# A change to a kernel

A Trainium2 kernel in raw Bass. Each change is traced through the code before it is run; then its result is given, and at the end why.

## The inputs

From the reference program:

~~~python
kernel_name = 'mk_xattn_ffn_d1_seqx_r2_0e7031'
~~~

The reference program's inputs, by name, type and shape:

~~~text
x: float32 [16, 256, 512]
ctx_1024: float32 [16, 256, 512]
L0_xattn_wq: float32 [512, 512]
L0_xattn_wk: float32 [512, 512]
L0_xattn_wv: float32 [512, 512]
L0_xattn_wo_w: float32 [512, 512]
L0_xattn_wo_b: float32 [512]
L0_ffn_W_in: float32 [512, 2048]
L0_ffn_b_in: float32 [2048]
L0_ffn_W_out: float32 [2048, 512]
L0_ffn_b_out: float32 [512]
~~~

## The kernel

This version passes the check below. Parts that the changes do not touch are left out, as marked.

~~~python
from contextlib import ExitStack
import numpy as np
import concourse.bass as bass
from concourse import mybir
ACT = mybir.ActivationFunctionType
ALU = mybir.AluOpType
AX_X = mybir.AxisListType.X
F32 = mybir.dt.float32
F32R = mybir.dt.float32r
BF16 = mybir.dt.bfloat16
F16 = mybir.dt.float16
I32 = mybir.dt.int32
ABSMAX = bass.bass_isa.ReduceOp.absmax
P = 128
NB, S, D = 16, 256, 512
H, DK = 16, 32
FF = 2048
TOK = NB * S
KC = D // P
NC4 = H // KC
WINDOW = 128
STACK = P // DK
MROW = 3 * DK
SLOTS = 8
HOT = DK + NC4 - 1
FC = FF // P
TT = 512
NT = TOK // TT
SUB = TT // P
KEPT = 2
SPILT = NT - KEPT
EPS = 1e-5
SCORE_SCALE = float(np.sqrt(DK))
CONSTS = 3
TABLES = 6
QMIN = 1e-8
MAGIC = 1.5 * 2.0 ** 23
NEG = float(np.finfo(np.float32).min)
LOADS = 8
RSQRT_SEED = float(0x5F3759DF)
LN_ST = 7
LN_SC = 14
def folded(a, axis):
    return np.concatenate(np.split(a, 2, axis)[:1] + [np.flip(np.split(a, 2, axis)[1], axis)], axis)
def constants():
    half = D // 2
# ... lines 47 to 55 left out
    hot = np.tile((np.arange(HOT) % NC4 == NC4 - 1).astype(np.float32), (P, 1))
# ... lines 57 to 62 left out
def build(nc, t):
# ... lines 64 to 66 left out
    x1_d = nc.dram_tensor("x1_scratch", [TOK, D], F32, kind="Internal").ap()
# ... lines 68 to 70 left out
    hid_d = nc.dram_tensor("hidden_scratch", [SPILT * FC, P, TT], F32, kind="Internal").ap()
    win_rows = t["winT"].rearrange("(j p) d -> j p d", p=P)
    wout_rows = t["wout"].rearrange("(j p) d -> j p d", p=P)
    with ExitStack() as ctx:
        def sem(name):
            return ctx.enter_context(nc.semaphore(name))
        def sb(name, shape, dt=F32, where=ctx):
            return where.enter_context(nc.sbuf_tensor(name, shape, dt))
# ... lines 79 to 147 left out
        wout_man = sb("wout_man", [P, FC], F32, pb)
        wp_s = sb("wp_s", [P, 2, 4], F32, pb)
        h_int = sb("h_int", [P, 4, TT], F32, pb)
        g_hi = sb("g_hi", [P, 4, TT], F16, pb)
        g_lo = sb("g_lo", [P, 4, TT], F16, pb)
        o_out = sb("o_out", [P, 2, D], F32, pb)
        pb.close()
        bank = [ctx.enter_context(nc.psum_tensor(f"bank{i}", [P, 512], F32)) for i in range(8)]
        ring = bank[0:2]
        third = [bank[i] for i in (0, 1, 3, 0, 1, 3, 0, 1, 0, 1, 4, 0, 1, 4, 0, 1)]
        before = [max([m for m in range(n) if third[m] is third[n]], default=None) for n in range(H)]
        kv_bank = bank[2:4]
        q_bank = bank[4:6]
        pv_bank = bank[6:8]
        den_bank = q_bank[1]
        c_in, ident_in, b_out_in = sem("c_in"), sem("ident_in"), sem("b_out_in")
        w_in = {n: sem("in_" + n) for n in ("wk", "wq", "wv", "wo")}
        w_hi_done, w_lo_done, const_done, sel_done = sem("w_hi_done"), sem("w_lo_done"), sem("const_done"), sem("sel_done")
        ctx_in, xln_in, xres_in, win_in, x1_out = (sem(n) for n in ("ctx_in", "xln_in", "xres_in", "win_in", "x1_out"))
# ... lines 167 to 170 left out
        c_hi, c_lo = sem("c_hi"), sem("c_lo")
        v_mm, o_mm, v_done = sem("v_mm"), sem("o_mm"), sem("v_done")
        qk_mm = {n: sem(n + "_mm") for n in ("q", "k")}
        rope_step = {n: sem(f"rope_{n}_step") for n in ("q", "k")}
        hi_done = {n: sem(n + "_hi_done") for n in ("q", "k")}
        lo_done = {n: sem(n + "_lo_done") for n in ("q", "k")}
# ... lines 177 to 179 left out
        st_mm, exp_done, p_ready, pv_mm = sem("st_mm"), sem("exp_done"), sem("p_ready"), sem("pv_mm")
        den_mm, den_done, share_mm, oT_out, onorm = (sem(n) for n in ("den_mm", "den_done", "share_mm", "oT_out", "onorm"))
        xres_b, res_done = sem("xres_b"), sem("res_done")
        wq_chain, wt_mm, wt_done = sem("wq_chain"), sem("wt_mm"), sem("wt_done")
# ... lines 184 to 199 left out
        ROPE_OPS = 6
        WQ_OPS = 7
        WO_OPS = 8
        AHEAD = 2
        LN2_OPS = 6
        MAX_COPIES = 2
        STAGED = 16 * (STACK - 1)
        STACKS = {"k": k_st, "q": q_st}
        def steps(e, step):
            step(0, 0, False, False, True, True)
            step(1, 1, False, True, True, True)
            with e.Fori(1, NB // 2 - 1) as i:
                step(2 * i, 0, True, True, True, True)
                step(2 * i + 1, 1, True, True, True, True)
            step(NB - 2, 0, True, True, True, False)
            step(NB - 1, 1, True, True, False, False)
        def wait(e, s, value):
            if isinstance(value, int) and value <= 0:
                return
            e.wait_ge(s, value)
        def chain(e, s, base, separate=False):
            n = [0]
            def link(ins):
                n[0] += 1
                ins.then_inc(s, 1)
                e.wait_ge(s, base + n[0])
                if separate:
                    apart(e)
            link.count = n
            return link
        def rsqrt_seed(dve, link, v, r):
            link(dve.tensor_scalar(r.bitcast(I32), v.bitcast(I32), 1, None, ALU.logical_shift_right))
            link(dve.tensor_scalar(r.bitcast(I32), r.bitcast(I32), -1.0, RSQRT_SEED, ALU.mult, ALU.add))
        def rsqrt(e, link, v, r, tmp):
            for _ in range(3):
                link(e.tensor_tensor(tmp, r, r, ALU.mult))
                yield
                link(e.tensor_tensor(tmp, tmp, v, ALU.mult))
                yield
                link(e.tensor_scalar(tmp, tmp, -0.5, 1.5, ALU.mult, ALU.add))
                yield
                link(e.tensor_tensor(r, r, tmp, ALU.mult))
                yield
        def apart(e):
            e.sem_inc(passed, 1)
# ... lines 245 to 251 left out
        def _(sp):
            def load_ctx(j):
                wait(sp, c_lo, KC * j)
                sp.dma_start(ctx_raw[:], ctx_cols[:, :, bass.ds(j * S, S)]).then_inc(ctx_in, 16)
            def load_xln(j):
                wait(sp, xt_mm, 2 * j)
                sp.dma_start(x_ln[:], x_rows[bass.ds(j, 1)].rearrange("o p s d -> p (o s) d")).then_inc(xln_in, 16)
            def load_xres(j):
                wait(sp, x1_out, 16 * j)
                apart(sp)
                wait(sp, y2_done, 2 * j)
                sp.dma_start(x_res[:], x_rows[bass.ds(j, 1)].rearrange("o p s d -> p (o s) d")).then_inc(xres_in, 16)
            def store_x1(j):
                sp.wait_ge(res_done, 2 * j + 2)
                sp.dma_start(x1_rows[bass.ds(j, 1)].rearrange("o p s d -> p (o s) d"), x_res[:]).then_inc(x1_out, 16)
            def load_win(j):
                wait(sp, wq_chain, WQ_OPS * j)
                sp.dma_start(w_raw[:], win_rows[bass.ds(j, 1)].rearrange("o p d -> p (o d)")).then_inc(win_in, 16)
            def stack_group(n, j, i):
                rows = slice(DK * i, DK * (i + 1))
                if i == 0:
                    sp.wait_ge(lo_done[n], KC * (j + 1))
                    apart(sp)
                wait(sp, st_mm, H * (j - 1) + KC * (i + 1))
                for r, part in enumerate({"k": (part_hi, part_lo, part_hi), "q": (part_hi, part_hi, part_lo)}[n]):
                    sp.dma_start(STACKS[n][DK * r:DK * (r + 1), KC * i:KC * (i + 1)].bitcast(F32),
                                 part[n][rows].bitcast(F32)).then_inc(stacked[n][i], 16)
            def stack_max(b):
                sp.wait_ge(mT_done, MAX_COPIES * (b + 1))
                for i in range(1, NC4):
                    sp.dma_start(q_st[MROW:P, KC * i:KC * (i + 1)].bitcast(F32),
                                 q_st[MROW:P, 0:KC].bitcast(F32)).then_inc(max_stacked[i - 1], 16)
            def load_xq(n, par):
                wait(sp, qt_mm, n - 1)
                sp.dma_start(xq[:, par], x1_tiles[bass.ds(n, 1)].rearrange("o p u d -> p (o u) d")).then_inc(b_in_sem[par], 16)
# ... lines 287 to 310 left out
            load_ctx(2)
            def step(b, has_o, has_proj, has_xt, has_next):
                if has_o:
                    load_xres(b - 1)
                if has_xt:
                    load_xln(b + 2)
                stack_max(b)
                if has_proj:
                    stack_group("k", b + 1, 0)
                    stack_group("k", b + 1, 1)
                    stack_group("q", b + 1, 0)
                    stack_group("q", b + 1, 1)
                    load_win(b + 1)
                if has_next:
                    load_ctx(b + 3)
                if has_proj:
                    stack_group("k", b + 1, 2)
                    stack_group("q", b + 1, 2)
                    stack_group("k", b + 1, 3)
                    stack_group("q", b + 1, 3)
                if has_o:
                    store_x1(b - 1)
# ... lines 333 to 348 left out
            def load_wout(j, par):
                wait(sp, wo_chain, WO_OPS * (j - 1))
                sp.dma_start(wo_raw[:, par], wout_rows[bass.ds(j, 1)].rearrange("o p d -> p (o d)")).then_inc(wo_raw_in[par], 16)
            def store_hidden(n):
                for f in range(FC):
                    sp.wait_ge(gelu_done, FC * n + f + 1)
                    sp.dma_start(hid_d[bass.ds(FC * n + f, 1)].rearrange("o p t -> p (o t)"), h_ring[:, f % 4]).then_inc(h_out[f % 4], 16)
            def tile_b(n, par, spilt, more):
                load_wout(2 * n, 0)
                load_wout(2 * n + 1, 1)
                if spilt:
                    store_hidden(n)
                if more:
                    load_xq(n + 2, par)
# ... lines 363 to 369 left out
            def load_xc(i, par, tile):
                wait(sp, qt_mm, NT)
                wait(sp, y_done, SUB * (i - 1))
                sp.dma_start(xq[:, par], x1_tiles[bass.ds(tile, 1)].rearrange("o p u d -> p (o u) d")).then_inc(xc_in[par], 16)
            def store_y(i, u, tile):
                sp.wait_ge(y_done, SUB * i + u + 1)
                sp.dma_start(out_tiles[tile, :, u], o_out[:, u % 2]).then_inc(y_out[u % 2], 16)
            def load_hidden(n, f):
                sp.dma_start(h_ring[:, f % LOADS], hid_d[FC * n + f]).then_inc(h_in[f % LOADS], 16)
            def tile_of(i):
                return SPILT + i if i < KEPT else i - KEPT
# ... lines 381 to 402 left out
        def _(pe):
            def split3(out, lhs, rhs, first, last):
                (l_hi, l_lo), (r_hi, r_lo) = lhs, rhs
                pe.matmul(out, l_hi, r_hi, start=first, stop=False)
                pe.matmul(out, l_hi, r_lo, start=False, stop=False)
                return pe.matmul(out, l_lo, r_hi, start=False, stop=last)
            def x_transposes(j, s):
                if s == 0:
                    pe.wait_ge(ln1_norm, 2 * j + 2)
                    wait(pe, wt_done, j - 1)
                    wait(pe, den_done, j - 1)
                    wait(pe, rope_step["q"], ROPE_OPS * j)
                for c in range(KC):
                    mm = pe.transpose(q_bank[s][:, c * P:(c + 1) * P], x_ln[:, s, c * P:(c + 1) * P], ident[:])
                mm.then_inc(xt_mm, 1)
            def shares(j):
                for half in range(2):
                    if half == 0:
                        pe.wait_ge(den_done, j + 1)
                    pe.wait_ge(oT_out, 2 * j + half + 1)
                    for a in range(2):
                        mm = pe.matmul(pv_bank[half][:, a * S:(a + 1) * S], pick[:, 2 * half + a], den_r, start=True, stop=True)
                    mm.then_inc(share_mm, 1)
            def v_tile(j, s, chunks=range(KC)):
                if chunks[0] == 0:
                    pe.wait_ge(rope_step["k"], ROPE_OPS * (j + 1))
                for c in chunks:
                    tok = slice(s * P, (s + 1) * P)
                    mm = split3(kv_bank[s][:], (cT_hi[:, c, tok], cT_lo[:, c, tok]),
                                (w_hi["wv"][:, c], w_lo["wv"][:, c]), c == 0, c == KC - 1)
                if chunks[-1] == KC - 1:
                    mm.then_inc(v_mm, 1)
            def qk_tile(j, which, half):
                src = (t_hi, t_lo) if which == "q" else (cT_hi, cT_lo)
                if which == "k":
                    if half == 0:
                        pe.wait_ge(c_hi, j + 1)
                        pe.wait_ge(c_lo, KC * (j + 1))
                    wait(pe, res_done, 2 * (j - 2) + half - 1)
                elif half == 0:
                    pe.wait_ge(xt_hi, 2 * j + 2)
                    pe.wait_ge(xt_lo, 2 * j + 2)
                dst = (kv_bank if which == "k" else q_bank)[half]
                w = "w" + which
                for a in range(2):
                    e = slice((2 * half + a) * P, (2 * half + a + 1) * P)
                    for c in range(KC):
                        mm = split3(dst[:, a * S:(a + 1) * S], (w_hi[w][:, c, e], w_lo[w][:, c, e]),
                                    (src[0][:, c], src[1][:, c]), c == 0, c == KC - 1)
                mm.then_inc(qk_mm[which], 1)
            def o_products(j, has_proj, after):
                for s in range(2):
                    if s == 1 and after is not None:
                        pe.wait_ge(exp_done, after)
                    tok = slice(s * P, (s + 1) * P)
                    pe.wait_ge(ot_hi, 2 * j + s + 1)
                    pe.wait_ge(ot_lo, 2 * j + s + 1)
                    if s == 0:
                        pe.wait_ge(w_lo_done, 4)
                    if has_proj:
                        pe.wait_ge(v_done, 2 * (j + 2) + s + 1)
                    else:
                        pe.wait_ge(res_done, 2 * j)
                    for c in range(KC):
                        parts = ((t_hi, "hi"), (t_hi, "lo"), (t_lo, "hi"))
                        for m, (part, w) in enumerate(parts):
                            mm = pe.matmul(kv_bank[s][:], part[:, c, tok], (w_hi if w == "hi" else w_lo)["wo"][:, c],
                                           start=c == 0 and m == 0, stop=c == KC - 1 and m == 2)
                            if c == KC - 1 and m == 2:
                                mm.then_inc(o_mm, 1)
                            yield
            def scores(b, n):
                if n % KC == 0:
                    for name in ("k", "q"):
                        pe.wait_ge(stacked[name][n // KC], STAGED * (b + 1))
                if n < 2:
                    wait(pe, exp_done, H * b)
                else:
                    pe.wait_ge(max_done, 2 * (H * b + n - 1))
                for qb in range(2):
                    mm = pe.matmul(ring[n % 2][:, qb * S:(qb + 1) * S], q_st[0:MROW, n, qb * P:(qb + 1) * P],
                                   k_st[0:MROW, n], start=True, stop=True)
                mm.then_inc(s_mm, 1)
            def max_transposes(b):
                pe.wait_ge(msplit, 2 * (b + 1))
                wait(pe, onorm, 2 * b)
                for qb in range(2):
                    mm = pe.transpose(pv_bank[1][:, qb * P:(qb + 1) * P], neg_max[:, qb], ident[:])
                mm.then_inc(mT_mm, 1)
            def scores_t(b, n, has_proj):
                if n in (0, 2):
                    pe.wait_ge(mT_done, MAX_COPIES * b + n // 2 + 1)
                elif n % KC == 0:
                    pe.wait_ge(max_stacked[n // KC - 1], 16 * (b + 1))
                if n < 2:
                    pe.wait_ge(max_done, 2 * H * (b + 1))
                elif n == 2 and has_proj:
                    pe.wait_ge(v_done, 2 * (b + 2))
                elif n == 2:
                    pe.wait_ge(res_done, 2 * (b - 1))
                elif n == 10 and has_proj:
                    pe.wait_ge(rope_step["q"], ROPE_OPS * (b + 2))
                elif n == 10:
                    pe.wait_ge(wt_done, b)
                if before[n] is not None:
                    pe.wait_ge(exp_done, H * b + before[n] + 1)
                for kb in range(2):
                    mm = pe.matmul(third[n][:, kb * S:(kb + 1) * S], k_st[:, n, kb * P:(kb + 1) * P],
                                   q_st[:, n], start=True, stop=True)
                mm.then_inc(st_mm, 1)
            def weighted(b, par, i, kb):
                if kb == 0:
                    pe.wait_ge(p_ready, H * b + KC * (i + 1))
                    if i == 0:
                        pe.wait_ge(v_done, 2 * (b + 1))
                        wait(pe, onorm, 2 * b)
                    elif i == 2:
                        pe.wait_ge(mT_done, MAX_COPIES * (b + 1))
                for c in range(KC):
                    n = KC * i + c
                    mm = pe.matmul(pv_bank[i // 2][DK * c:DK * (c + 1), (i % 2) * S:(i % 2 + 1) * S],
                                   v_sb[:, par, kb, n], probs[:, n % SLOTS, kb], start=kb == 0, stop=kb == 1)
                if kb == 1:
                    mm.then_inc(pv_mm, 1)
            def denominators(b, i, kb, has_proj):
                if i == 0 and kb == 0:
                    wait(pe, den_done, b)
                    if has_proj:
                        pe.wait_ge(rope_step["q"], ROPE_OPS * (b + 2))
                one_hot = hot[:, NC4 - 1 - i:NC4 - 1 - i + DK]
                for c in range(KC):
                    n = KC * i + c
                    mm = pe.matmul(den_bank[DK * c:DK * (c + 1), 0:S], one_hot, probs[:, n % SLOTS, kb],
                                   start=i == 0 and kb == 0, stop=i == NC4 - 1 and kb == 1)
                if kb == 1:
                    mm.then_inc(den_mm, 1)
            def clump(b, par, i, has_proj):
                for kb in range(2):
                    weighted(b, par, i, kb)
                for kb in range(2):
                    denominators(b, i, kb, has_proj)
            def w_transposes(b, has_proj):
                pe.wait_ge(wq_chain, WQ_OPS * (b + 1))
                if has_proj:
                    pe.wait_ge(rope_step["q"], ROPE_OPS * (b + 2))
                else:
                    pe.wait_ge(wt_done, b)
                pe.wait_ge(exp_done, H * b + 14)
                dst = q_bank[0][:].bitcast(BF16)
                for c in range(KC):
                    mm = pe.transpose(dst[:, c * P:(c + 1) * P], w_q[:, c * P:(c + 1) * P], ident_b[:])
                mm.then_inc(wt_mm, 1)
            pe.wait_ge(ident_in, 32)
            pe.wait_ge(const_done, CONSTS)
            pe.wait_ge(w_lo_done, 1)
            qk_tile(0, "k", 0)
            x_transposes(0, 0)
# ... lines 560 to 568 left out
            LAG = 2 * KC - 1
            def step(b, par, has_c, has_o, has_proj, has_xt):
                tiles = [[] for _ in range(H // 2)]
                if has_proj:
                    tiles[0] += [lambda: qk_tile(b + 1, "k", 0)]
                    tiles[1] += [lambda: qk_tile(b + 1, "k", 1), lambda: x_transposes(b + 1, 0), lambda: x_transposes(b + 1, 1)]
                if has_o:
                    tiles[2] += [lambda: shares(b - 1)]
                if has_proj:
                    tiles[3] += [lambda: qk_tile(b + 1, "q", 0)]
                    tiles[4] += [lambda: qk_tile(b + 1, "q", 1)]
                    tiles[5] += [lambda: v_tile(b + 1, 0)]
                    tiles[6] += [lambda: v_tile(b + 1, 1, range(2))]
                    tiles[7] += [lambda: v_tile(b + 1, 1, range(2, KC))]
                for n in range(H):
                    scores(b, n)
                    if n % 2:
                        for tile in tiles[n // 2]:
                            tile()
                heavy = o_products(b - 1, has_proj, H * b + 6) if has_o else iter(())
                for _ in range(4):
                    next(heavy, None)
                max_transposes(b)
                for _ in range(2):
                    next(heavy, None)
                for n in range(H):
                    scores_t(b, n, has_proj)
                    next(heavy, None)
                    if n >= LAG and n % KC == KC - 1:
                        next(heavy, None)
                        clump(b, par, n // KC - 1, has_proj)
                assert next(heavy, "none") == "none"
                w_transposes(b, has_proj)
                clump(b, par, NC4 - 1, has_proj)
            steps(pe, step)
            shares(NB - 1)
            for _ in o_products(NB - 1, False, None):
                pass
            pe.wait_ge(res_done, 2 * NB)
            pe.drain().then_inc(a_done, 1)
            pe.wait_ge(a_done, 4)
            def q_transposes(n, par):
                for u in range(SUB):
                    pe.wait_ge(z_round, SUB * n + u + 1)
                    if u == 0:
                        wait(pe, qt_lo, KC * n)
                        wait(pe, qt_hi, KC * n)
                    for c in range(KC):
                        mm = pe.transpose(bank[4 + c][:, u * P:(u + 1) * P], xq[:, par, u, c * P:(c + 1) * P], ident[:])
                mm.then_inc(qt_mm, 1)
            def hidden_chunk(n, par, f):
                wait(pe, gelu_done, FC * n + f - 3)
                for c in range(KC):
                    if f == 0:
                        pe.wait_ge(qt_lo, KC * n + c + 1)
                    for part in (qT_hi, qT_lo):
                        mm = pe.matmul(bank[f % 4][:], win_int[:, c, f * P:(f + 1) * P], part[:, par, c],
                                       start=c == 0 and part is qT_hi, stop=c == KC - 1 and part is qT_lo)
                mm.then_inc(h_mm, 1)
            def tile_b(n, par, more):
                for f in range(FC):
                    hidden_chunk(n, par, f)
                    if f == 9 and more:
                        q_transposes(n + 1, 1 - par)
# ... lines 633 to 642 left out
            def tile_c(i, par):
                wait(pe, y_done, SUB * (i - 1))
                for f in range(FC):
                    pe.wait_ge(ghi_done, FC * i + f + 1)
                    pe.wait_ge(glo_done, FC * i + f + 1)
                    for u in range(SUB):
                        for part in (g_hi, g_lo):
                            mm = pe.matmul(bank[4 * par + u][:], part[:, f % 4, u * P:(u + 1) * P], wout_int[:, f],
                                           start=f == 0 and part is g_hi, stop=f == FC - 1 and part is g_lo)
                    mm.then_inc(y_mm, 1)
# ... lines 653 to 658 left out
        def _(act):
            def split_hi(which, j, src=roped):
                act.wait_ge(rope_step[which], ROPE_OPS * (j + 1))
                for i in range(NC4):
                    wait(act, stacked[which][i], STAGED * j)
                act.copy(part_hi[which][:], src[:]).then_inc(hi_done[which], 1)
            def ctx_hi(j):
                act.wait_ge(ctx_in, 16 * (j + 1))
                wait(act, v_mm, 2 * j)
                act.copy(cT_hi[:], ctx_raw[:]).then_inc(c_hi, 1)
            def norm1(j):
                act.wait_ge(ln1_chain, LN_SC * (j + 1))
                for s in range(2):
                    act.activation(x_ln[:, s], x_ln[:, s], ACT.Identity, bias=nmr[:, s:s + 1],
                                   scale=rstd[:, s:s + 1]).then_inc(ln1_norm, 1)
            def lead(src, s, done):
                act.copy(t_hi[:, :, s * P:(s + 1) * P], src[s][:].rearrange("p (c t) -> p c t", c=KC)).then_inc(done, 1)
            def xt_lead(j, s):
                act.wait_ge(xt_mm, 2 * j + s + 1)
                lead(q_bank, s, xt_hi)
            def oT_copy(j, half):
                act.wait_ge(pv_mm, NC4 * j + 2 * (half + 1))
                if half == 0:
                    wait(act, ot_lo, 2 * j)
                act.copy(oT[:, 2 * half:2 * half + 2].rearrange("p i t -> p (i t)"), pv_bank[half][:]).then_inc(oT_out, 1)
            def ot_lead(j, s, has_q):
                act.wait_ge(onorm, 2 * (j + 1))
                if s == 0 and has_q:
                    act.wait_ge(qk_mm["q"], 2 * (j + 3))
                tok = slice(s * P, (s + 1) * P)
                act.copy(t_hi[:, :, tok], oT[:, :, tok]).then_inc(ot_hi, 1)
            def v_copy(j, par, s):
                act.wait_ge(v_mm, 2 * j + s + 1)
                act.copy(v_sb[:, par, s], kv_bank[s][:].rearrange("p (h d) -> p h d", h=H)).then_inc(v_done, 1)
            def centre(j, s):
                act.wait_ge(ln2_chain, LN2_OPS * j + 3 * s + 2)
                if s == 0:
                    wait(act, dmax_done, 2 * j - 1)
                act.activation(rt[:, s].rearrange("p c t -> p (c t)"), x_res[:, s], ACT.Identity, bias=mv[:, 1, s, 0:1], scale=-1.0).then_inc(y2_done, 1)
            def max_copy(b, i, c=slice(0, KC)):
                act.wait_ge(mT_mm, b + 1)
                act.copy(q_st[MROW:P, KC * i + c.start:KC * i + c.stop, :],
                         pv_bank[1][MROW:P, 0:S].rearrange("p (o t) -> p o t", o=1).to_broadcast([P - MROW, c.stop - c.start, S])).then_inc(mT_done, 1)
            def softmax_exp(b, n):
                act.wait_ge(st_mm, H * b + n + 1)
                if n % KC == 0:
                    wait(act, den_mm, NC4 * b + n // KC - 1)
                act.activation(probs[:, n % SLOTS].rearrange("p k q -> p (k q)"), third[n][:], ACT.Exp,
                               scale=SCORE_SCALE).then_inc(exp_done, 1)
            def weight_hi(n):
                act.wait_ge(w_in[n], 16)
                act.copy(w_hi[n][:], weight_stage[n]).then_inc(w_hi_done, 1)
# ... lines 711 to 719 left out
            weight_hi("wo")
            split_hi("k", 0, oT)
            split_hi("q", 0)
            v_copy(0, 0, 0)
            v_copy(0, 0, 1)
            ctx_hi(1)
            def step(b, par, has_c, has_o, has_proj, has_xt):
                if has_proj:
                    norm1(b + 1)
                if has_c:
                    centre(b - 2, 1)
                if has_proj:
                    xt_lead(b + 1, 0)
                    xt_lead(b + 1, 1)
                if has_proj:
                    split_hi("k", b + 1)
                if has_o:
                    ot_lead(b - 1, 0, has_proj)
                    ot_lead(b - 1, 1, has_proj)
                if has_proj:
                    v_copy(b + 1, 1 - par, 0)
                    v_copy(b + 1, 1 - par, 1)
                max_copy(b, 0, slice(0, 2))
                max_copy(b, 0, slice(2, KC))
                for n in range(H):
                    softmax_exp(b, n)
                    if n == 4 and has_proj:
                        split_hi("q", b + 1)
                    if n == 8 and has_xt:
                        ctx_hi(b + 2)
                    if n == 14:
                        oT_copy(b, 0)
                        if has_o:
                            centre(b - 1, 0)
                oT_copy(b, 1)
                act.wait_ge(wt_mm, b + 1)
                act.copy(win_int[:, :, bass.ds(b * P, P)],
                         q_bank[0][:].bitcast(BF16)[:, 0:D].rearrange("p (c f) -> p c f", c=KC)).then_inc(wt_done, 1)
            steps(act, step)
            centre(NB - 2, 1)
            ot_lead(NB - 1, 0, False)
            ot_lead(NB - 1, 1, False)
            centre(NB - 1, 0)
            centre(NB - 1, 1)
            act.wait_ge(y2_done, 2 * NB)
            act.drain().then_inc(a_done, 1)
            act.wait_ge(a_done, 4)
            act.wait_ge(bset, 7)
            def scale_tile(n, par):
                act.wait_ge(b_in_sem[par], 8 * n + (16 if par == 0 else 8))
                for u in range(SUB):
                    col = bass.ds(SUB * n + u, 1)
                    act.activation(xq[:, par, u], xq[:, par, u], ACT.Identity, bias=x_b[:, col],
                                   scale=x_a[:, col]).then_inc(z_done, 1)
            def lead(n, par):
                act.wait_ge(qt_mm, n + 1)
                for c in range(KC):
                    act.copy(qT_hi[:, par, c], bank[4 + c][:]).then_inc(qt_hi, 1)
            def tile_b(n, par, spilt, more):
                for f in range(FC):
# ... lines 780 to 806 left out
            def lead_c(i, f):
                act.wait_ge(g_done, FC * i + f + 1)
                if f >= 4:
                    act.wait_ge(y_mm, FC * i + f - 3)
                else:
                    wait(act, y_mm, FC * i + f - 3)
                act.copy(g_hi[:, f % 4], h_int[:, f % 4]).then_inc(ghi_done, 1)
            def scale_c(i, f, src, spilt):
                if spilt:
                    act.wait_ge(h_in[f % LOADS], 16 * (FC // LOADS) * src + 16 * (f // LOADS) + 16)
                wait(act, glo_done, FC * i + f - 3)
                wait(act, ghi_done, FC * i + f - 3)
                chunk = h_ring[:, f % LOADS] if spilt else h_kept[:, FC * src + f]
                act.activation(h_int[:, f % 4], chunk, ACT.Identity, bias=magic_c[:], scale=tiny[:, 5:6]).then_inc(hint_done, 1)
            def tile_c(i, src, spilt, following):
                for f in range(FC):
                    if f + AHEAD < FC:
                        scale_c(i, f + AHEAD, src, spilt)
                    elif following:
                        scale_c(i + 1, f + AHEAD - FC, *following)
                    lead_c(i, f)
# ... lines 828 to 835 left out
        def _(dve):
            def moments(link, src, which, s):
                link(dve.bn_stats(bn[:, which, s], src[:, s]))
                apart(dve)
                link(dve.bn_aggr(mv[:, which, s], bn[:, which, s]))
            def ln1_moments(j):
                dve.wait_ge(xln_in, 16 * (j + 1))
                wait(dve, ln1_chain, LN_SC * j)
                link = chain(dve, ln1_moment, LN_ST * j)
                moments(link, x_ln, 0, 0)
                moments(link, x_ln, 0, 1)
                wait(dve, ln1_norm, 2 * j)
                apart(dve)
                link(dve.tensor_scalar(veps[:], mv[:, 0, :, 1], EPS, None, ALU.add))
                rsqrt_seed(dve, link, veps[:], rstd[:])
                assert link.count[0] == LN_ST
            def ln2_moments(j, s):
                dve.wait_ge(res_done, 2 * j + s + 1)
                link = chain(dve, ln2_chain, LN2_OPS * j + 3 * s)
                moments(link, x_res, 1, s)
                link(dve.tensor_copy(ln2_mv[:, bass.ds(2 * j + s, 1)], mv[:, 1, s:s + 1]))
            def largest(j, s):
                dve.wait_ge(y2_done, 2 * j + s + 1)
                dve.tensor_reduce(dmax[:, bass.ds(2 * j + s, 1)], rt[:, s].rearrange("p c t -> p (c t)"), AX_X, ALU.max,
                                  apply_absolute_value=True).then_inc(dmax_done, 1)
            def residual(j, s):
                dve.wait_ge(o_mm, 2 * j + s + 1)
                if s == 0:
                    dve.wait_ge(xres_b, 2 * (j + 1))
                dve.tensor_tensor(x_res[:, s], kv_bank[s][:], x_res[:, s], ALU.add).then_inc(res_done, 1)
            def row_maxima(b, n):
                dve.wait_ge(s_mm, H * b + n + 1)
                apart(dve)
                for qb in range(2):
                    sc = ring[n % 2][:, qb * S:(qb + 1) * S]
                    dve.tensor_tensor_reduce(sc, sc, mask[:, (1 - qb) * P:(1 - qb) * P + S], 1.0, NEG, ALU.add, ALU.max,
                                             row_max[:, qb, n:n + 1]).then_inc(max_done, 1)
            def split_max(b):
                dve.wait_ge(max_done, 2 * H * (b + 1))
                dve.tensor_scalar(neg_max[:, :, MROW:MROW + H].bitcast(F32R), row_max[:], -1.0, None, ALU.mult).then_inc(msplit, 1)
                dve.wait_ge(msplit, 2 * b + 1)
                dve.scalar_tensor_tensor(out=neg_max[:, :, MROW + H:P].bitcast(F32R), in0=row_max[:], scalar=-1.0,
                                         in1=neg_max[:, :, MROW:MROW + H], op0=ALU.mult, op1=ALU.subtract).then_inc(msplit, 1)
            def rotate(j, which, half, dst=roped, first=False):
                base = ROPE_OPS * j + 3 * half
                a, b = (z[:].rearrange("p (c s) -> p c s", c=2) for z in (q_bank if which == "q" else kv_bank))
                cos, sin = rope[:, 0], rope[:, 1]
                s = rope_step[which]
                if half == 0:
                    dve.wait_ge(qk_mm[which], 2 * (j + 1))
                    if which == "k":
                        wait(dve, lo_done["q"], KC * j)
                        wait(dve, dmax_done, 2 * (j - 2))
                    elif not first:
                        dve.wait_ge(lo_done["k"], KC * (j + 1))
                dve.tensor_tensor(rt[:, 0], a, (cos, sin)[half], ALU.mult).then_inc(s, 1)
                dve.tensor_tensor(rt[:, 1], b, (sin, cos)[half], ALU.mult).then_inc(s, 1)
                dve.wait_ge(s, base + 2)
                dve.tensor_tensor(dst[:, 2 * half:2 * half + 2], rt[:, 0], rt[:, 1],
                                  (ALU.subtract, ALU.add)[half]).then_inc(s, 1)
                dve.wait_ge(s, base + 3)
            def rest(src, s, lead, count, done):
                dve.wait_ge(lead, count)
                tok = slice(s * P, (s + 1) * P)
                dve.tensor_tensor(t_lo[:, :, tok], src[s][:].rearrange("p (c t) -> p c t", c=KC),
                                  t_hi[:, :, tok].bitcast(F32), ALU.subtract).then_inc(done, 1)
            def xt_rest(j, s):
                rest(q_bank, s, xt_hi, 2 * j + s + 1, xt_lo)
            def invert(b):
                dve.wait_ge(den_mm, NC4 * (b + 1))
                wait(dve, share_mm, 2 * b)
                dve.reciprocal(den_r, den_bank[:, 0:S]).then_inc(den_done, 1)
            def normalise(b, half):
                dve.wait_ge(share_mm, 2 * b + half + 1)
                part = oT[:, 2 * half:2 * half + 2].rearrange("p i t -> p (i t)")
                dve.tensor_tensor(part, part, pv_bank[half][:], ALU.mult).then_inc(onorm, 1)
            def quantise_win(b):
                dve.wait_ge(win_in, 16 * (b + 1))
                link = chain(dve, wq_chain, WQ_OPS * b)
                link(dve.tensor_reduce(w_s[:, 0:1], w_raw[:], AX_X, ALU.max, apply_absolute_value=True))
                link(dve.tensor_scalar(w_s[:, 1:2], w_s[:, 0:1], QMIN, None, ALU.max))
                link(dve.reciprocal(w_s[:, 2:3], w_s[:, 1:2]))
                link(dve.tensor_scalar(w_s[:, 3:4], w_s[:, 2:3], 127.0, None, ALU.mult))
                link(dve.tensor_scalar(w_raw[:], w_raw[:], w_s[:, 3:4], MAGIC, ALU.mult, ALU.add))
                wait(dve, wt_mm, b)
                link(dve.tensor_scalar(w_q[:], w_raw[:], MAGIC, None, ALU.subtract))
                link(dve.tensor_copy(win_amax[:, bass.ds(b, 1)], w_s[:, 1:2]))
                assert link.count[0] == WQ_OPS
# ... lines 924 to 929 left out
            def weight_lo(i, n):
                dve.wait_ge(w_hi_done, i + 1)
                dve.tensor_tensor(w_lo[n][:], weight_stage[n], w_hi[n][:].bitcast(F32), ALU.subtract).then_inc(w_lo_done, 1)
            def ctx_rest(c):
                if c == 0:
                    dve.wait_ge(c_hi, 1)
                dve.tensor_tensor(cT_lo[:, c], ctx_raw[:, c], cT_hi[:, c].bitcast(F32), ALU.subtract).then_inc(c_lo, 1)
# ... lines 937 to 946 left out
            rotate(0, "q", 0, roped, True)
            rotate(0, "q", 1, roped, True)
            ln1_moments(1)
            weight_lo(3, "wo")
            def step(b, par, has_c, has_o, has_proj, has_xt):
                between = {p: [] for p in range(H // 2)}
                if has_o:
                    between[0] += [lambda: invert(b - 1)]
                    between[5] += [lambda: normalise(b - 1, 0), lambda: normalise(b - 1, 1)]
                if has_c:
                    between[1] += [lambda: ln2_moments(b - 2, 1)]
                    between[2] += [lambda: largest(b - 2, 1)]
                if has_proj:
                    between[2] += [lambda: xt_rest(b + 1, 0), lambda: xt_rest(b + 1, 1)]
                    between[3] += [lambda: rotate(b + 1, "k", 0)]
                    between[4] += [lambda: rotate(b + 1, "k", 1)]
                for n in range(H):
                    row_maxima(b, n)
                    if n % 2:
                        for work in between[n // 2]:
                            work()
                split_max(b)
                if has_proj:
                    rotate(b + 1, "q", 0)
                    rotate(b + 1, "q", 1)
                quantise_win(b)
                if has_xt:
                    ln1_moments(b + 2)
                if has_o:
                    residual(b - 1, 0)
                    ln2_moments(b - 1, 0)
                    largest(b - 1, 0)
                    residual(b - 1, 1)
            steps(dve, step)
            def ot_rest(j, s):
                dve.wait_ge(ot_hi, 2 * j + s + 1)
                tok = slice(s * P, (s + 1) * P)
                dve.tensor_tensor(t_lo[:, :, tok], oT[:, :, tok], t_hi[:, :, tok].bitcast(F32), ALU.subtract).then_inc(ot_lo, 1)
            ln2_moments(NB - 2, 1)
            invert(NB - 1)
            largest(NB - 2, 1)
            normalise(NB - 1, 0)
            normalise(NB - 1, 1)
            ot_rest(NB - 1, 0)
            ot_rest(NB - 1, 1)
            residual(NB - 1, 0)
            ln2_moments(NB - 1, 0)
            largest(NB - 1, 0)
            residual(NB - 1, 1)
            ln2_moments(NB - 1, 1)
            link = chain(dve, ln2_end, 0)
            link(dve.tensor_scalar(veps2, ln2_mv[:, :, 1], EPS, None, ALU.add))
            rsqrt_seed(dve, link, veps2, ln2_r[:])
            largest(NB - 1, 1)
            for _ in range(3):
                link(dve.tensor_tensor(nt_t2, ln2_r[:], ln2_r[:], ALU.mult))
# ... lines 1003 to 1020 left out
            def round_tile(n, par):
                for u in range(SUB):
                    dve.wait_ge(z_done, SUB * n + u + 1)
                    dve.tensor_scalar(xq[:, par, u], xq[:, par, u], MAGIC, MAGIC, ALU.add, ALU.subtract).then_inc(z_round, 1)
            def rest(n, par):
                for c in range(KC):
                    dve.wait_ge(qt_hi, KC * n + c + 1)
                    dve.tensor_tensor(qT_lo[:, par, c], bank[4 + c][:], qT_hi[:, par, c], ALU.subtract).then_inc(qt_lo, 1)
            def quantise_wout(j, par):
                link = chain(dve, wo_chain, WO_OPS * j)
                col = bass.ds(j, 1)
                s = wp_s[:, par]
                dve.wait_ge(wo_raw_in[par], 8 * j + (16 if par == 0 else 8))
                link(dve.tensor_reduce(s[:, 0:1], wo_raw[:, par], AX_X, ALU.max, apply_absolute_value=True))
                link(dve.tensor_scalar(s[:, 1:2], s[:, 0:1], QMIN, None, ALU.max))
# ... lines 1036 to 1077 left out
            def integers(i, f):
                dve.wait_ge(hint_done, FC * i + f + 1)
                dve.tensor_scalar(h_int[:, f % 4], h_int[:, f % 4], MAGIC, wout_man[:, f:f + 1],
                                  ALU.subtract, ALU.mult).then_inc(g_done, 1)
            def result(i, par, u):
                if u == 0:
                    dve.wait_ge(y_mm, FC * (i + 1))
                    dve.wait_ge(xc_b, SUB * (i + 1))
                if u < 2:
                    wait(dve, y_out[u], 32 * i)
                else:
                    dve.wait_ge(y_out[u % 2], 32 * i + 16)
                dve.scalar_tensor_tensor(out=o_out[:, u % 2], in0=bank[4 * par + u][:], scalar=tiny[:, 6:7],
                                         in1=xq[:, par, u], op0=ALU.mult, op1=ALU.add).then_inc(y_done, 1)
            def tile_c(i, par, has_last, has_next):
                for f in range(FC):
                    if f + 1 < FC:
                        integers(i, f + 1)
                    elif has_next:
                        integers(i + 1, 0)
                    dve.wait_ge(ghi_done, FC * i + f + 1)
                    dve.tensor_tensor(g_lo[:, f % 4], h_int[:, f % 4], g_hi[:, f % 4], ALU.subtract).then_inc(glo_done, 1)
                    if f in (2, 4, 6, 8) and has_last:
                        result(i - 1, 1 - par, f // 2 - 1)
# ... lines 1102 to 1112 left out
        def _(pool):
            def split_lo(which, j, quarter, src=roped):
                c = quarter
                if quarter == 0:
                    pool.wait_ge(hi_done[which], j + 1)
                pool.tensor_tensor(part_lo[which][:, c], src[:, c], part_hi[which][:, c].bitcast(F32), ALU.subtract).then_inc(lo_done[which], 1)
            def ctx_lo(j, quarter):
                c = quarter
                if quarter == 0:
                    pool.wait_ge(c_hi, j + 1)
                pool.tensor_tensor(cT_lo[:, c], ctx_raw[:, c], cT_hi[:, c].bitcast(F32), ALU.subtract).then_inc(c_lo, 1)
            def ot_rest(j, s):
                pool.wait_ge(ot_hi, 2 * j + s + 1)
                tok = slice(s * P, (s + 1) * P)
                pool.tensor_tensor(t_lo[:, :, tok], oT[:, :, tok], t_hi[:, :, tok].bitcast(F32), ALU.subtract).then_inc(ot_lo, 1)
            def bias_x(j):
                pool.wait_ge(xres_in, 16 * (j + 1))
                for s in range(2):
                    pool.tensor_tensor(x_res[:, s], x_res[:, s], wo_b[:], ALU.add).then_inc(xres_b, 1)
            def ln1_scale(j):
                pool.wait_ge(ln1_moment, LN_ST * (j + 1))
                link = chain(pool, ln1_chain, LN_SC * j, separate=True)
                apart(pool)
                for _ in rsqrt(pool, link, veps[:], rstd[:], nt_t[:]):
                    yield
                link(pool.tensor_tensor(nmr[:], mv[:, 0, :, 0], rstd[:], ALU.mult))
                yield
                link(pool.tensor_scalar(nmr[:], nmr[:], -1.0, None, ALU.mult))
                assert link.count[0] == LN_SC
                yield
            def band(b, n):
                pool.wait_ge(exp_done, H * b + n + 1)
                apart(pool)
                far = probs[:, n % SLOTS].rearrange("p k q -> p (k q)")[:, P:3 * P].rearrange("p (o q) -> p o q", o=2)
                pool.affine_select(out=far, in_=far, compare_op=ALU.is_ge, fill=0.0, base=1 - P,
                                   pattern=[[0, 2], [1, P]], channel_multiplier=1).then_inc(p_ready, 1)
# ... lines 1149 to 1153 left out
            for c in range(KC):
                ctx_lo(1, c)
            def step(b, par, has_c, has_o, has_proj, has_xt):
                if has_proj:
                    for _ in ln1_scale(b + 1):
                        pass
                if has_o:
                    bias_x(b - 1)
                if has_proj:
                    for c in range(KC):
                        split_lo("k", b + 1, c)
                if has_o:
                    ot_rest(b - 1, 0)
                    ot_rest(b - 1, 1)
                for n in range(H):
                    band(b, n)
                    if 4 <= n < 8 and has_proj:
                        split_lo("q", b + 1, n - 4)
                    if n in (8, 9, 10, 11) and has_xt:
                        ctx_lo(b + 2, n - 8)
# ... lines 1174 to 1183 left out
            def bias_tile(i, par):
                pool.wait_ge(xc_in[par], 8 * i + (16 if par == 0 else 8))
                for u in range(SUB):
                    pool.tensor_tensor(xq[:, par, u], xq[:, par, u], b_out[:], ALU.add).then_inc(xc_b, 1)
# ... lines 1188 to 1190 left out
_WEIGHTS = {"wq": "L0_xattn_wq", "wk": "L0_xattn_wk", "wv": "L0_xattn_wv", "wo": "L0_xattn_wo_w"}
def kernel(**inputs):
# ... lines 1193 to 1200 left out
    arrays["wo_b"] = np.tile(a["L0_xattn_wo_b"], (P, 1))
# ... lines 1202 to 1204 left out
    arrays["b_out"] = np.tile(a["L0_ffn_b_out"], (P, 1))
# ... lines 1206 to 1208 left out
    t = {n: nc.dram_tensor("in_" + n, v.shape, mybir.dt.from_np(v.dtype), kind="ExternalInput").ap()
         for n, v in arrays.items()}
    t["out"] = nc.dram_tensor("out_0", (TOK, D), F32, kind="ExternalOutput").ap()
# ... lines 1212 to 1215 left out
~~~

## The check

Each version is built for the chip and then run in the instruction-level simulator with its race detector on. The run must end, and the outputs must be finite and agree with the reference within bounds. A version can fail by a data race, a semaphore race, a deadlock, NaN or inf, wrong values, a read of memory that it has not written, or a refusal by the build. The simulator fills memory that was never written with NaN and refuses most reads of bytes that still belong to an earlier tile. The race detector takes semaphore waits and drains, with what follows from them, as order. Queue order serves between TensorE's matmuls and transposes, except in the row-tile case below; on another engine it does not order a compute instruction's write after an earlier compute instruction's read, whatever the distance. It also counts as data races, when nothing orders them, two engines on one PSUM bank and 32-partition quadrant, reads included; two matmuls from different row tiles of one tiling mode into one bank and quadrant; and two Pool instructions in which different Q7 cores both read or both write the same 16 partitions, the cores being counted from each operand's start partition. A wait on an engine's compute instruction covers its earlier compute instructions. Most reads of SBUF or PSUM bytes last written under another tensor's name are refused, padding included.

## Change 1, to the kernel above

~~~diff
--- before.py
+++ after.py
@@ -154,7 +154,7 @@
         pb.close()
         bank = [ctx.enter_context(nc.psum_tensor(f"bank{i}", [P, 512], F32)) for i in range(8)]
         ring = bank[0:2]
-        third = [bank[i] for i in (0, 1, 3, 0, 1, 3, 0, 1, 0, 1, 4, 0, 1, 4, 0, 1)]
+        third = [bank[i] for i in (0, 1, 6, 0, 1, 6, 0, 1, 0, 1, 2, 0, 1, 2, 0, 1)]
         before = [max([m for m in range(n) if third[m] is third[n]], default=None) for n in range(H)]
         kv_bank = bank[2:4]
         q_bank = bank[4:6]
@@ -439,6 +439,8 @@
                         pe.wait_ge(c_hi, j + 1)
                         pe.wait_ge(c_lo, KC * (j + 1))
                     wait(pe, res_done, 2 * (j - 2) + half - 1)
+                    if half == 0:
+                        wait(pe, exp_done, H * (j - 1) - 2)
                 elif half == 0:
                     pe.wait_ge(xt_hi, 2 * j + 2)
                     pe.wait_ge(xt_lo, 2 * j + 2)
@@ -450,10 +452,8 @@
                         mm = split3(dst[:, a * S:(a + 1) * S], (w_hi[w][:, c, e], w_lo[w][:, c, e]),
                                     (src[0][:, c], src[1][:, c]), c == 0, c == KC - 1)
                 mm.then_inc(qk_mm[which], 1)
-            def o_products(j, has_proj, after):
+            def o_products(j, has_proj):
                 for s in range(2):
-                    if s == 1 and after is not None:
-                        pe.wait_ge(exp_done, after)
                     tok = slice(s * P, (s + 1) * P)
                     pe.wait_ge(ot_hi, 2 * j + s + 1)
                     pe.wait_ge(ot_lo, 2 * j + s + 1)
@@ -489,21 +489,17 @@
                 for qb in range(2):
                     mm = pe.transpose(pv_bank[1][:, qb * P:(qb + 1) * P], neg_max[:, qb], ident[:])
                 mm.then_inc(mT_mm, 1)
-            def scores_t(b, n, has_proj):
+            def scores_t(b, n, has_o):
                 if n in (0, 2):
                     pe.wait_ge(mT_done, MAX_COPIES * b + n // 2 + 1)
                 elif n % KC == 0:
                     pe.wait_ge(max_stacked[n // KC - 1], 16 * (b + 1))
                 if n < 2:
                     pe.wait_ge(max_done, 2 * H * (b + 1))
-                elif n == 2 and has_proj:
-                    pe.wait_ge(v_done, 2 * (b + 2))
-                elif n == 2:
-                    pe.wait_ge(res_done, 2 * (b - 1))
-                elif n == 10 and has_proj:
-                    pe.wait_ge(rope_step["q"], ROPE_OPS * (b + 2))
+                elif n == 10 and has_o:
+                    pe.wait_ge(res_done, 2 * (b - 1) + 1)
                 elif n == 10:
-                    pe.wait_ge(wt_done, b)
+                    pe.wait_ge(v_done, 2 * (b + 2) - 1)
                 if before[n] is not None:
                     pe.wait_ge(exp_done, H * b + before[n] + 1)
                 for kb in range(2):
@@ -516,6 +512,7 @@
                     if i == 0:
                         pe.wait_ge(v_done, 2 * (b + 1))
                         wait(pe, onorm, 2 * b)
+                        pe.wait_ge(exp_done, H * b + 6)
                     elif i == 2:
                         pe.wait_ge(mT_done, MAX_COPIES * (b + 1))
                 for c in range(KC):
@@ -547,7 +544,6 @@
                     pe.wait_ge(rope_step["q"], ROPE_OPS * (b + 2))
                 else:
                     pe.wait_ge(wt_done, b)
-                pe.wait_ge(exp_done, H * b + 14)
                 dst = q_bank[0][:].bitcast(BF16)
                 for c in range(KC):
                     mm = pe.transpose(dst[:, c * P:(c + 1) * P], w_q[:, c * P:(c + 1) * P], ident_b[:])
@@ -585,24 +581,24 @@
                     if n % 2:
                         for tile in tiles[n // 2]:
                             tile()
-                heavy = o_products(b - 1, has_proj, H * b + 6) if has_o else iter(())
-                for _ in range(4):
-                    next(heavy, None)
+                heavy = o_products(b - 1, has_proj) if has_o else iter(())
+                def some(count):
+                    for _ in range(count):
+                        next(heavy, None)
+                some(4)
                 max_transposes(b)
-                for _ in range(2):
-                    next(heavy, None)
-                for n in range(H):
-                    scores_t(b, n, has_proj)
-                    next(heavy, None)
-                    if n >= LAG and n % KC == KC - 1:
-                        next(heavy, None)
+                some(4)
+                for n, count in enumerate((1, 2, 2, 3, 1, 1, 1, 0, 1, 1, 1, 0, 1, 1, 0, 0)):
+                    scores_t(b, n, has_o)
+                    some(count)
+                    if n in (7, 11, 15):
                         clump(b, par, n // KC - 1, has_proj)
                 assert next(heavy, "none") == "none"
                 w_transposes(b, has_proj)
                 clump(b, par, NC4 - 1, has_proj)
             steps(pe, step)
             shares(NB - 1)
-            for _ in o_products(NB - 1, False, None):
+            for _ in o_products(NB - 1, False):
                 pass
             pe.wait_ge(res_done, 2 * NB)
             pe.drain().then_inc(a_done, 1)
@@ -726,8 +722,6 @@
             def step(b, par, has_c, has_o, has_proj, has_xt):
                 if has_proj:
                     norm1(b + 1)
-                if has_c:
-                    centre(b - 2, 1)
                 if has_proj:
                     xt_lead(b + 1, 0)
                     xt_lead(b + 1, 1)
@@ -747,16 +741,17 @@
                         split_hi("q", b + 1)
                     if n == 8 and has_xt:
                         ctx_hi(b + 2)
-                    if n == 14:
+                    if n == 12:
                         oT_copy(b, 0)
-                        if has_o:
-                            centre(b - 1, 0)
+                    if n == 13 and has_o:
+                        centre(b - 1, 0)
+                if has_o:
+                    centre(b - 1, 1)
                 oT_copy(b, 1)
                 act.wait_ge(wt_mm, b + 1)
                 act.copy(win_int[:, :, bass.ds(b * P, P)],
                          q_bank[0][:].bitcast(BF16)[:, 0:D].rearrange("p (c f) -> p c f", c=KC)).then_inc(wt_done, 1)
             steps(act, step)
-            centre(NB - 2, 1)
             ot_lead(NB - 1, 0, False)
             ot_lead(NB - 1, 1, False)
             centre(NB - 1, 0)
@@ -953,9 +948,6 @@
                 if has_o:
                     between[0] += [lambda: invert(b - 1)]
                     between[5] += [lambda: normalise(b - 1, 0), lambda: normalise(b - 1, 1)]
-                if has_c:
-                    between[1] += [lambda: ln2_moments(b - 2, 1)]
-                    between[2] += [lambda: largest(b - 2, 1)]
                 if has_proj:
                     between[2] += [lambda: xt_rest(b + 1, 0), lambda: xt_rest(b + 1, 1)]
                     between[3] += [lambda: rotate(b + 1, "k", 0)]
@@ -969,22 +961,24 @@
                 if has_proj:
                     rotate(b + 1, "q", 0)
                     rotate(b + 1, "q", 1)
+                if has_o:
+                    residual(b - 1, 0)
+                    ln2_moments(b - 1, 0)
                 quantise_win(b)
+                if has_o:
+                    residual(b - 1, 1)
+                    ln2_moments(b - 1, 1)
+                    largest(b - 1, 0)
                 if has_xt:
                     ln1_moments(b + 2)
                 if has_o:
-                    residual(b - 1, 0)
-                    ln2_moments(b - 1, 0)
-                    largest(b - 1, 0)
-                    residual(b - 1, 1)
+                    largest(b - 1, 1)
             steps(dve, step)
             def ot_rest(j, s):
                 dve.wait_ge(ot_hi, 2 * j + s + 1)
                 tok = slice(s * P, (s + 1) * P)
                 dve.tensor_tensor(t_lo[:, :, tok], oT[:, :, tok], t_hi[:, :, tok].bitcast(F32), ALU.subtract).then_inc(ot_lo, 1)
-            ln2_moments(NB - 2, 1)
             invert(NB - 1)
-            largest(NB - 2, 1)
             normalise(NB - 1, 0)
             normalise(NB - 1, 1)
             ot_rest(NB - 1, 0)
~~~

### Trace

1. The hunks in order.
   - `third`: banks 3 and 4 become 6 and 2. Slots 2 and 5 use bank 6 (`pv_bank[0]`); slots 10 and 13 use bank 2 (`kv_bank[0]`).
   - `qk_tile`: an extra `exp_done` wait for "k", half 0.
   - `o_products`: `after` and its wait are removed.
   - `scores_t`: takes `has_o`; the n == 2 waits go, and n == 10 waits on `res_done` or `v_done`.
   - `weighted`: adds `exp_done` H*b+6.
   - `w_transposes`: loses `exp_done` H*b+14.
   - PE `step`: product counts are redistributed.
   - ACT `step`: `centre(b - 2, 1)` becomes `centre(b - 1, 1)` at the end; `oT_copy(b, 0)` moves to n == 12 and `centre(b - 1, 0)` to n == 13. The tail loses one `centre`.
   - DVE `step` and tail: `residual`, `ln2_moments` and `largest` for s = 1 move into the same step; `residual(b - 1, 0)` goes before `quantise_win`.

2. Does the generator run out exactly? `o_products` yields 2*4*3 = 24 times. The calls are 4 + 4, then 1+2+2+3+1+1+1+0+1+1+1+0+1+1+0+0 = 16, so 24. The next call gives "none" and the assert holds. With `has_o` false, `iter(())` gives "none" too. Product 12, the last of s = 0, falls in n = 2 (8+1+2 = 11 before it); 21 are issued before `scores_t(b, 10)`. The s = 0 group in bank 2 is closed before slot 10 starts there.

3. Bank 6, slot 2. Earlier users are `shares(b-1)` and `normalise(b-1, 0)`, a DVE read. `max_transposes` has `wait(pe, onorm, 2 * b)`, and `normalise(b-1, 1)` brings `onorm` to 2b. `oT_copy(b-1, 0)` read the bank before `shares`, which waited `oT_out`. At b = 0 neither exists within the steps. Slot 5 has `before[5] = 2`, waiting exp_done 16b+3.

4. Bank 6, `weighted(b, i=0)`, called after n = 7. Is exp 5 finished? `pe.wait_ge(exp_done, H * b + 6)` says so, and `p_ready` 16b+4 alone would not reach it, although `kb == 0` waits KC*(i+1). The new line closes it. Scores use 128 contraction rows, as does `weighted`, so no different row tiles meet there. The Trainium skill's PSUM page gives `first_mm` a clear of bits over the bank on the written quadrants; the score groups in bank 6 are complete by then, so nothing is lost.

5. Bank 2, slot 10. For b = 1, `pe.wait_ge(res_done, 2 * (b - 1) + 1)` is 1, reached by `residual(0, 0)`, the DVE reader of `kv_bank[0]`. At b = 8 it is 15, reached by `residual(7, 0)` = 2*7+1. At b = 15 it is 29. `v_copy(b+1, 0)` read bank 2 before `o_products` s = 0, which waited v_done 2(b+1)+1. At b = 0 the wait is v_done 3, exactly `v_copy(1, 0)`. Slot 13 waits exp_done 16b+11 through `before[13] = 10`.

6. Who writes bank 2 after exp 13? In step b+1 it is `qk_tile(b+2, "k", 0)`. It comes after `scores(b+1, 0)` and `scores(b+1, 1)`, with `wait(pe, exp_done, H * b)` at that step's b, so every exponential of the previous step is done; the new wait (H*(j-1)-2, here 16(b+1)-2) agrees. Step 15 has no `qk_tile`, but `scores(15, 0)` waits exp_done 240. In the tail, `o_products(15)` waits `ot_hi` 31, incremented by an ACT copy after all of exp (15, n), and a wait on an engine's compute instruction covers its earlier compute instructions.

7. Bank 3, with the `after` wait gone. No `third` slot names it. Product 13 waits v_done 2(b+1)+2, so `v_copy(b+1, 1)` is over. At b = 15 it waits res_done 28, after `residual(13, 1)`. Its own reader, `residual(b-1, 1)`, is met by `qk_tile(b+2, "k", 1)` waiting res_done 2b, which is 2(b-1)+2.

8. Banks 4 and 5, with waits removed. No exp reads bank 4 now, so `w_transposes` needs only rope_step["q"] 6(b+2), or wt_done b at the last step. Both remain. `denominators` keeps `den_done` b and the rope wait at i = 0.

9. Is there a cycle through the new n = 10 wait? DVE reaches `residual(b-1, 0)` after `row_maxima`, `split_max` and `rotate("q")`. It needs o_mm 2b-1, issued on PE at n = 2, and xres_b 2b from `bias_x(b-1)`. Pool gets there after `ln1_scale(b+1)`, fed by DVE's `ln1_moments(b+1)` of step b-1. SP's `load_xres(b-1)` stands first in its step and waits y2_done 2(b-1), produced at the end of ACT's step b-1. None needs slot 10 of step b.

10. `quantise_win(b)` now follows `residual(b-1, 0)`. SP's `load_win(b+1)` waits wq_chain 7(b+1) and so stalls until then, but `load_xres` and `stack_max` precede it. `win_in` for b was issued one step earlier, and wt_mm b is from the prior step. No ring closes.

11. ACT: `oT_copy(b, 0)` after exp 12 waits pv_mm 4b+2, clumps 0 and 1. PE issues clump 1 after n = 11, before slot 12. `ot_lo` 2b protects `oT` from Pool's `ot_rest` and, through its `ot_hi` waits, from ACT's own earlier read.
   `centre(b-1, 0)` waits ln2_chain 6(b-1)+2, before `quantise_win`. `centre(b-1, 1)` waits 6(b-1)+5, from `ln2_moments(b-1, 1)`, which needs o_mm 2b, product 24 at n = 13. DVE's `largest(b-1, 0)` waits y2_done 2b-1 and `largest(b-1, 1)` waits 2b, after all the chain values ACT wants.

12. Is `rt` safe? `centre(b-1, 0)` overwrites what rotate q(b+1) read; `dve.wait_ge(s, base + 3)` precedes the residual and so the ln2 increment. `centre(b-1, 1)` overwrites `rt[:, 1]`, last read by `largest(b-2, 1)`, yet its dmax wait is only for s == 0. With projection, `rotate("k")` waits dmax_done 2(b-1), which is that `largest`. At b = 15 there is no rotate, but ln2_chain 89 is a later DVE instruction than `largest(13, 1)` and its wait covers it. In the tail, `centre(15, 1)` waits ln2_chain 95, later than `largest(14, 1)`.
   In the other direction, rotate k(b+2) in step b+1 waits dmax_done 2b, hence both `largest(b-1, ·)`.

13. `mv[:, 1, s]` is read by ACT as bias. `ln2_moments(b-1, s)` rewrites it after DVE waited y2_done 2(b-1) in `largest(b-2, 1)`. The s = 1 moments before `largest(b-1, 0)` touch only the s = 1 slices. `x_res`: `load_xres(b-1)` waits y2_done 2(b-1) and x1_out 16(b-1), covering centre, statistics and store of b-2.

14. First and last trips. Step 1 now handles both halves of 0: ln2_chain goes 0 to 6, dmax 0 to 2, and step 2's rotate k(3) waits dmax 2. Step 15 does both halves of 14, so removing the three tail calls leaves ln2_chain at 90 = 6*15 and dmax at 30; `centre(15, 0)` waits 29. Counts and bases agree.

15. The preamble of PE (560 to 568) and any aliases of `den_r` are left out; nothing is concluded from them. No printed access is found unordered and no wait unreachable. The riskiest new access is slot 10 into bank 2 beside `residual(b-1, 0)`, closed by `pe.wait_ge(res_done, 2 * (b - 1) + 1)`; next is `rt[:, 1]` at b = 15, closed by the ln2_chain wait. The forecast is a pass.

Verdict before the run: it passes the check (chance of passing: 86 in 100).

### Result

The version passed the check. It also gave the right result on a Trainium2 chip.

## Why change 1 passed

A near version failed with a data race:

~~~text
PsumBankConflict: PSUM bank conflict (core 0): PE WRITE(bank6) and the earlier Activation READ(bank6) both use PSUM bank 6, partitions 0-31, and nothing orders them: the earlier instruction is Activation instruction #31 and engine PE is only synchronized with Activation instructions through #29.
Prior Instruction I-5587 : ACT Activation wait:S[st_mm]>=6 out=[dt.float32@probs_set+2560:[[4096, 128], [1, 512]]] in=[dt.float32@bank6_set:[[512, 128], [1, 512]], 0, 5.656854249492381, 0] func=ActivationFunctionType.Exp  update:S[exp_done]++1
[cut]
~~~

From that version to this one:

~~~diff
--- before.py
+++ after.py
@@ -513,4 +513,5 @@
                         pe.wait_ge(v_done, 2 * (b + 1))
                         wait(pe, onorm, 2 * b)
+                        pe.wait_ge(exp_done, H * b + 6)
                     elif i == 2:
                         pe.wait_ge(mT_done, MAX_COPIES * (b + 1))
~~~

The most exposed place is the first `weighted` clump, which writes bank 6 (`pv_bank[0]`) soon after slot 5 of `third` put scores there. It is called after `scores_t(b, 7)`. By then `before[7]` is 4, so PE holds only exp_done 16b+5; `p_ready` 16b+4 reaches `band(b, 3)` and so exponential 3. Exponential 5, the sixth, is not covered. `pe.wait_ge(exp_done, H * b + 6)` covers it.

The near version differs only by that line. Its message names the ACT read: `wait:S[st_mm]>=6`, input bank 6, output offset 2560 = 5 * 512, which is exponential 5 at b = 0. It is ACT instruction #31, and PE was synchronized through #29. With `split_hi("q", b + 1)` between exponentials 4 and 5, #29 is exponential 4, as `before[7]` gives. The PE write is not printed; it is likely the c = 0 matmul of `weighted(0, 0, 0, 0)`, since no `scores_t` of the step uses bank 6 after slot 5.

The rule comes from the message and the check: two engines on one PSUM bank and quadrant need order. The Trainium skill's PSUM page calls the overlap a real `PSUM_COLLISION`; the near version on a chip is not run. Bank 2 is held by `pe.wait_ge(res_done, 2 * (b - 1) + 1)`, or by `v_done` 3 at b = 0.

The trace in hindsight. The forecast was right. Step 4 decided it: it asked whether exponential 5 is finished before `weighted` writes bank 6 and closed that with exp_done 16b+6, the line whose absence gave the near version's race. It did not mention that `before[7]` already gives 16b+5, one short. Two details are false, without effect on the forecast. Step 1 says that `residual` for s = 1 moves into the same step, but `residual(b - 1, 1)` was already in step b; only `ln2_moments` and `largest` change step. Step 12 says that `rt[:, 1]` was last read by `largest(b-2, 1)`; with projection the later reader is `rotate(b + 1, "q", 1)`, which the same ln2_chain wait covers. Recounted: 24 products, 21 of them before slot 10, product 24 at n = 13; ln2_chain 90 and dmax_done 30 after step 15. Step 15 ranked bank 2 as the riskiest access; the only failing run shown concerns bank 6. Step 15 drew nothing from the left-out PE preamble and the aliases of `den_r`; the pass shows no fault there in the simulator, and the chip run gave the right result.

To carry over. When a PSUM bank is lent to a second use, count the last reader of the borrowed slots against the waits the next writer really holds: here the waits for the probabilities and for slot 7 reached exponentials 3 and 4, while the last reader of bank 6 was exponential 5.
